# DLRM tower kernel: activation waits in the top MLP's PSUM evacuation, and the gather queue's slot handshake

A Trainium2 kernel in raw Bass, reviewed for correctness before it was run.

## The reference

~~~python
import numpy as np
import jax
import jax.numpy as jnp
def _softmax(x, axis=-1):
    return jax.nn.softmax(x, axis=axis)
def _gelu(x):
    return jax.nn.gelu(x, approximate=True)
def _silu(x):
    return jax.nn.silu(x)
def _sigmoid(x):
    return jax.nn.sigmoid(x)
def _layernorm(x, axis=-1, eps=1e-05):
    m = jnp.mean(x, axis=axis, keepdims=True)
    v = jnp.var(x, axis=axis, keepdims=True)
    return (x - m) / jnp.sqrt(v + eps)
def _scatter_add(tgt, idx, src, axis=0):
    return tgt.at[idx].add(src)
def _segment_sum(src, seg, n):
    return jax.ops.segment_sum(src, seg, n)
kernel_name = 'mk_dlrm_tower_d1_rec_r8_5143cf'
def setup_inputs(seed: int=0):
    np.random.seed(seed)
    _w = jnp.asarray
    def _rec_inputs():
        import jax
        import jax.numpy as jnp
        _tk = jax.random.key(seed)
        dense_ctx = jax.random.normal(jax.random.fold_in(_tk, 190), (2048, 16), jnp.float32)
        ids = jnp.stack([jax.random.randint(jax.random.fold_in(_tk, 200 + f), (2048,), 0, v, jnp.int32) for f, v in enumerate([12500, 125000, 1250, 1250, 125000, 12500, 1000, 12500, 1000, 1250, 12500, 125000, 1000, 12500, 12500, 1250, 1250, 1000, 12500, 12500, 125000, 1000, 1000, 1250, 1000, 1250])], axis=1)
        tbl_0 = 0.05 * jax.random.normal(jax.random.fold_in(_tk, 500 + 0), (12500, 32), jnp.float32)
        tbl_1 = 0.05 * jax.random.normal(jax.random.fold_in(_tk, 500 + 1), (125000, 32), jnp.float32)
        tbl_2 = 0.05 * jax.random.normal(jax.random.fold_in(_tk, 500 + 2), (1250, 32), jnp.float32)
        tbl_3 = 0.05 * jax.random.normal(jax.random.fold_in(_tk, 500 + 3), (1250, 32), jnp.float32)
        tbl_4 = 0.05 * jax.random.normal(jax.random.fold_in(_tk, 500 + 4), (125000, 32), jnp.float32)
        tbl_5 = 0.05 * jax.random.normal(jax.random.fold_in(_tk, 500 + 5), (12500, 32), jnp.float32)
        tbl_6 = 0.05 * jax.random.normal(jax.random.fold_in(_tk, 500 + 6), (1000, 32), jnp.float32)
        tbl_7 = 0.05 * jax.random.normal(jax.random.fold_in(_tk, 500 + 7), (12500, 32), jnp.float32)
        tbl_8 = 0.05 * jax.random.normal(jax.random.fold_in(_tk, 500 + 8), (1000, 32), jnp.float32)
        tbl_9 = 0.05 * jax.random.normal(jax.random.fold_in(_tk, 500 + 9), (1250, 32), jnp.float32)
        tbl_10 = 0.05 * jax.random.normal(jax.random.fold_in(_tk, 500 + 10), (12500, 32), jnp.float32)
        tbl_11 = 0.05 * jax.random.normal(jax.random.fold_in(_tk, 500 + 11), (125000, 32), jnp.float32)
        tbl_12 = 0.05 * jax.random.normal(jax.random.fold_in(_tk, 500 + 12), (1000, 32), jnp.float32)
        tbl_13 = 0.05 * jax.random.normal(jax.random.fold_in(_tk, 500 + 13), (12500, 32), jnp.float32)
        tbl_14 = 0.05 * jax.random.normal(jax.random.fold_in(_tk, 500 + 14), (12500, 32), jnp.float32)
        tbl_15 = 0.05 * jax.random.normal(jax.random.fold_in(_tk, 500 + 15), (1250, 32), jnp.float32)
        tbl_16 = 0.05 * jax.random.normal(jax.random.fold_in(_tk, 500 + 16), (1250, 32), jnp.float32)
        tbl_17 = 0.05 * jax.random.normal(jax.random.fold_in(_tk, 500 + 17), (1000, 32), jnp.float32)
        tbl_18 = 0.05 * jax.random.normal(jax.random.fold_in(_tk, 500 + 18), (12500, 32), jnp.float32)
        tbl_19 = 0.05 * jax.random.normal(jax.random.fold_in(_tk, 500 + 19), (12500, 32), jnp.float32)
        tbl_20 = 0.05 * jax.random.normal(jax.random.fold_in(_tk, 500 + 20), (125000, 32), jnp.float32)
        tbl_21 = 0.05 * jax.random.normal(jax.random.fold_in(_tk, 500 + 21), (1000, 32), jnp.float32)
        tbl_22 = 0.05 * jax.random.normal(jax.random.fold_in(_tk, 500 + 22), (1000, 32), jnp.float32)
        tbl_23 = 0.05 * jax.random.normal(jax.random.fold_in(_tk, 500 + 23), (1250, 32), jnp.float32)
        tbl_24 = 0.05 * jax.random.normal(jax.random.fold_in(_tk, 500 + 24), (1000, 32), jnp.float32)
        tbl_25 = 0.05 * jax.random.normal(jax.random.fold_in(_tk, 500 + 25), (1250, 32), jnp.float32)
        _rk = jax.random.fold_in(_tk, 7)
        W_top1 = 0.0606339 * jax.random.normal(jax.random.fold_in(_tk, 801), (272, 512), jnp.float32)
        W_top2 = 0.0441942 * jax.random.normal(jax.random.fold_in(_tk, 802), (512, 256), jnp.float32)
        W_top3 = 0.0625 * jax.random.normal(jax.random.fold_in(_tk, 803), (256, 1), jnp.float32)
        b_top1 = jnp.zeros((512,), jnp.float32)
        b_top2 = jnp.zeros((256,), jnp.float32)
        return (dense_ctx, ids, tbl_0, tbl_1, tbl_2, tbl_3, tbl_4, tbl_5, tbl_6, tbl_7, tbl_8, tbl_9, tbl_10, tbl_11, tbl_12, tbl_13, tbl_14, tbl_15, tbl_16, tbl_17, tbl_18, tbl_19, tbl_20, tbl_21, tbl_22, tbl_23, tbl_24, tbl_25, W_top1, b_top1, W_top2, b_top2, W_top3)
    dense_ctx, ids, tbl_0, tbl_1, tbl_2, tbl_3, tbl_4, tbl_5, tbl_6, tbl_7, tbl_8, tbl_9, tbl_10, tbl_11, tbl_12, tbl_13, tbl_14, tbl_15, tbl_16, tbl_17, tbl_18, tbl_19, tbl_20, tbl_21, tbl_22, tbl_23, tbl_24, tbl_25, W_top1, b_top1, W_top2, b_top2, W_top3 = _rec_inputs()
    def _L0_rec_setup():
        import jax, jax.numpy as jnp
        import numpy as np
        M_FIELDS = 26
        H1 = 128
        H2 = 128
        BATCH = 256
        EMB_K = 32
        def _cin_layer(x_prev, x0, W, b):
            return jnp.einsum('bik,bjk,hij->bhk', x_prev, x0, W) + b[None, :, None]
        key = jax.random.key(seed)
        k0, k1, k2, k3, k4 = jax.random.split(key, 5)
        inputs = jax.random.normal(k0, (BATCH, M_FIELDS, EMB_K), dtype=jnp.float32)
        W1 = jax.random.normal(k1, (H1, M_FIELDS, M_FIELDS), dtype=jnp.float32) * 0.05
        b1 = jax.random.normal(k2, (H1,), dtype=jnp.float32) * 0.05
        W2 = jax.random.normal(k3, (H2, H1, M_FIELDS), dtype=jnp.float32) * 0.05
        b2 = jax.random.normal(k4, (H2,), dtype=jnp.float32) * 0.05
        return {'inputs': inputs, 'W1': W1, 'b1': b1, 'W2': W2, 'b2': b2}
    _L0_rec_all = _L0_rec_setup()
    _L0_rec_in = {k: v for k, v in _L0_rec_all.items() if k in ('W1', 'b1', 'W2', 'b2')}
    del _L0_rec_all
    return {'dense_ctx': dense_ctx, 'ids': ids, 'tbl_0': tbl_0, 'tbl_1': tbl_1, 'tbl_2': tbl_2, 'tbl_3': tbl_3, 'tbl_4': tbl_4, 'tbl_5': tbl_5, 'tbl_6': tbl_6, 'tbl_7': tbl_7, 'tbl_8': tbl_8, 'tbl_9': tbl_9, 'tbl_10': tbl_10, 'tbl_11': tbl_11, 'tbl_12': tbl_12, 'tbl_13': tbl_13, 'tbl_14': tbl_14, 'tbl_15': tbl_15, 'tbl_16': tbl_16, 'tbl_17': tbl_17, 'tbl_18': tbl_18, 'tbl_19': tbl_19, 'tbl_20': tbl_20, 'tbl_21': tbl_21, 'tbl_22': tbl_22, 'tbl_23': tbl_23, 'tbl_24': tbl_24, 'tbl_25': tbl_25, 'W_top1': W_top1, 'b_top1': b_top1, 'W_top2': W_top2, 'b_top2': b_top2, 'W_top3': W_top3, 'L0_rec_W1': _L0_rec_in['W1'], 'L0_rec_b1': _L0_rec_in['b1'], 'L0_rec_W2': _L0_rec_in['W2'], 'L0_rec_b2': _L0_rec_in['b2']}
def reference(dense_ctx, ids, tbl_0, tbl_1, tbl_2, tbl_3, tbl_4, tbl_5, tbl_6, tbl_7, tbl_8, tbl_9, tbl_10, tbl_11, tbl_12, tbl_13, tbl_14, tbl_15, tbl_16, tbl_17, tbl_18, tbl_19, tbl_20, tbl_21, tbl_22, tbl_23, tbl_24, tbl_25, W_top1, b_top1, W_top2, b_top2, W_top3, L0_rec_W1, L0_rec_b1, L0_rec_W2, L0_rec_b2):
    import jax
    import jax.numpy as jnp
    def _L0_rec_ref(inputs, W1, b1, W2, b2):
        import jax, jax.numpy as jnp
        import numpy as np
        M_FIELDS = 26
        H1 = 128
        H2 = 128
        BATCH = 256
        EMB_K = 32
        def _cin_layer(x_prev, x0, W, b):
            return jnp.einsum('bik,bjk,hij->bhk', x_prev, x0, W) + b[None, :, None]
        x1 = _cin_layer(inputs, inputs, W1, b1)
        x2 = _cin_layer(x1, inputs, W2, b2)
        res = jnp.concatenate([x1, x2], axis=1)
        return jnp.sum(res, axis=-1)
    e = jnp.stack([tbl_0[ids[:, 0]], tbl_1[ids[:, 1]], tbl_2[ids[:, 2]], tbl_3[ids[:, 3]], tbl_4[ids[:, 4]], tbl_5[ids[:, 5]], tbl_6[ids[:, 6]], tbl_7[ids[:, 7]], tbl_8[ids[:, 8]], tbl_9[ids[:, 9]], tbl_10[ids[:, 10]], tbl_11[ids[:, 11]], tbl_12[ids[:, 12]], tbl_13[ids[:, 13]], tbl_14[ids[:, 14]], tbl_15[ids[:, 15]], tbl_16[ids[:, 16]], tbl_17[ids[:, 17]], tbl_18[ids[:, 18]], tbl_19[ids[:, 19]], tbl_20[ids[:, 20]], tbl_21[ids[:, 21]], tbl_22[ids[:, 22]], tbl_23[ids[:, 23]], tbl_24[ids[:, 24]], tbl_25[ids[:, 25]]], axis=1)
    z = _L0_rec_ref(e, L0_rec_W1, L0_rec_b1, L0_rec_W2, L0_rec_b2)
    z = z.reshape(z.shape[0], -1)
    h = jnp.concatenate([z, dense_ctx], axis=1)
    h = jnp.maximum(h @ W_top1 + b_top1, 0.0)
    h = jnp.maximum(h @ W_top2 + b_top2, 0.0)
    y = h @ W_top3
    return y
_drawn_inputs = setup_inputs
def setup_inputs(seed=0):
    import zlib
    import numpy as np
    out = dict(_drawn_inputs(seed))
    spreads = {'b_top1': (0.0, 2.0), 'b_top2': (0.0, 0.8)}
    factors = {'tbl_0': 8.0,
     'tbl_1': 8.0,
     'tbl_2': 8.0,
     'tbl_3': 8.0,
     'tbl_4': 8.0,
     'tbl_5': 8.0,
     'tbl_6': 8.0,
     'tbl_7': 8.0,
     'tbl_8': 8.0,
     'tbl_9': 8.0,
     'tbl_10': 8.0,
     'tbl_11': 8.0,
     'tbl_12': 8.0,
     'tbl_13': 8.0,
     'tbl_14': 8.0,
     'tbl_15': 8.0,
     'tbl_16': 8.0,
     'tbl_17': 8.0,
     'tbl_18': 8.0,
     'tbl_19': 8.0,
     'tbl_20': 8.0,
     'tbl_21': 7.832,
     'tbl_22': 8.0,
     'tbl_23': 8.0,
     'tbl_24': 8.0,
     'tbl_25': 8.0,
     'L0_rec_W1': 8.0,
     'L0_rec_W2': 4.286,
     'dense_ctx': 6.194}
    for name, (base, spread) in spreads.items():
        noise = np.random.default_rng([zlib.crc32(name.encode()), seed]).standard_normal(out[name].shape)
        drawn = base * np.exp(spread * noise) if base else spread * noise
        out[name] = jnp.asarray(drawn.astype(out[name].dtype))
    for name, factor in factors.items():
        out[name] = (out[name] * factor).astype(out[name].dtype)
    return out
~~~

## The kernel before

This version failed with a data race:

~~~text
PsumBankConflict: PSUM bank conflict (core 0): Activation READ(psH0) and the earlier PE WRITE(psH0) both use PSUM bank 5, partitions 0-31, and nothing orders them: the earlier instruction is PE instruction #416 and engine Activation is only synchronized with PE instructions through #414. Two engines may not access one 2048-byte PSUM bank within the same 32-partition quadrant at the same time, reads included and whether or not their bytes overlap (here partitions 0-127 on PE and 0-127 on Activation): the bank is one single-ported RAM per partition and the hardware does not arbitrate. On trn2 the NEFF runs to completion and NRT reports TRAINIUM_NC_ERROR_TYPE_PSUM_COLLISION (NRT_EXEC_COMPLETED_WITH_ERR, code 1004), a colliding read can return corrupted data and a colliding Activation or DVE write is mostly dropped; measured for every pairing of a PE write, an Activation read or write and a DVE read or write in one block, clean across quadrants and across banks. Order the two with a semaphore wait, or put them on different banks. (neuron-cc's scheduler fences such pairs, in a pass concourse does not run; Tile serializes the accesses to each PSUM bank.)
Prior Instruction I-1450 :  PE Matmult out=[dt.float32@psH0_set+256:[[512, 128], [1, 256]]] in=[dt.float32@Dbuf_set+13056:[[17602, 128], [1, 256]], dt.float32@wt1_set+640:[[1536, 128], [1, 128]]] start_tensor_calc=False stop_tensor_calc=False tile_size=(128, 128) tile_position=(0, 0) 
[cut]
~~~

~~~python
from contextlib import ExitStack
import concourse.bass as bass
from concourse import mybir
F32 = mybir.dt.float32
I32 = mybir.dt.int32
ALU = mybir.AluOpType
ACT = mybir.ActivationFunctionType
def tri(n):
    return n * (n + 1) // 2
def build_dlrm_tower(nc, t):
    B, F = t["ids"].shape
    K = t["tbl_0"].shape[1]
    H = t["W1"].shape[0]
    DC = t["denseT"].shape[0]
    N1 = t["W_top1"].shape[1]
    N2 = t["W_top2"].shape[1]
    Q = 128 // K
    TILE = 128
    GR = TILE // Q
    HG = GR // 2
    CT = 2
    CB = CT * TILE
    CHUNKS = B // CB
    QUAD = 4
    QT = GR // QUAD
    QC = CT * QT
    QH = HG // QUAD
    FH = F // 2
    LOW = 4
    NP = F + 1
    CONST = FH
    HI = tri(FH) - tri(LOW)
    ROW_AHI = FH + 1
    ROW_ALO = ROW_AHI + HI
    ROW_BLO = ROW_ALO + tri(LOW)
    ROW_BHI = ROW_BLO + tri(LOW)
    ROWS = ROW_BHI + HI
    Y_ROWS = ROW_BHI
    X_ROWS = ROWS - ROW_ALO
    COLS = NP - LOW
    W1N = F * F + 1
    CU = -(-FH // 4)
    UY, UZ_Y, UX = 0, COLS, COLS + 1
    UZ_X, UZ_C = UX + COLS, UX + COLS + 1
    UNITS = UZ_C + CU
    def pos(f):
        return f if f < FH else f + 1
    def block(half, q):
        return (0, q, q) if half == 0 else (F - 1 - q, F - 1, F - 1 - q)
    def row(half, q):
        if half == 0:
            return ROW_ALO + tri(q) if q < LOW else ROW_AHI + tri(q) - tri(LOW)
        return ROW_BLO + tri(q) if q < LOW else ROW_BHI + tri(q) - tri(LOW)
    with ExitStack() as ctx:
        def sb(name, shape, dt=F32):
            return ctx.enter_context(nc.sbuf_tensor(name, shape, dt))
        def bank(name):
            return ctx.enter_context(nc.psum_tensor(name, [128, 512], F32))
        def sem(name):
            return ctx.enter_context(nc.semaphore(name))
        idx = sb("idx", [128, CT, F], I32)
        emb = sb("emb", [128, CT, NP, K])
        embT = sb("embT", [128, CT, NP, GR])
        P = sb("P", [128, 2, HG, ROWS])
        M = sb("M", [128, 2, HG, Q, NP])
        wz = sb("wz", [128, UNITS, H])
        w1 = sb("w1", [128, F, F])
        w1s = sb("w1s", [128, W1N])
        w2t = sb("w2t", [128, F, H])
        b12 = sb("b12", [128, 2])
        ident = sb("ident", [128, 128])
        wt1 = sb("wt1", [128, 3, N1])
        wt2 = sb("wt2", [128, N1 // 128, N2])
        wt3 = sb("wt3", [128, N2 // 128])
        bt = sb("bt", [128, N1 // 128 + N2 // 128])
        dense = sb("dense", [DC, B])
        yrow = sb("yrow", [1, B])
        Dbuf = sb("Dbuf", [128, F * W1N])
        D = Dbuf[:, :].rearrange("h (x c) -> h x c", x=F)
        D4 = D[:, :, 0:F * F].rearrange("h x (y z) -> h x y z", y=F)
        TN = COLS * CB
        TY = Dbuf[:, 0:TN].rearrange("p (j b) -> p j b", j=COLS)
        TX = Dbuf[:, TN:2 * TN].rearrange("p (j b) -> p j b", j=COLS)
        o = 2 * TN
        TC = Dbuf[:, o:o + CU * CB].rearrange("p (u b) -> p u b", u=CU)
        o += CU * CB
        zs = Dbuf[:, o:o + 2 * CB].rearrange("p (z b) -> p z b", z=2)
        o += 2 * CB
        h1 = Dbuf[:, o:o + N1 // 128 * CB].rearrange("p (m b) -> p m b", b=CB)
        o += N1 // 128 * CB
        h2 = Dbuf[:, o:o + N2 // 128 * CB].rearrange("p (m b) -> p m b", b=CB)
        assert o + N2 // 128 * CB <= F * W1N
        stY = sb("stY", [128, COLS + 1, Y_ROWS])
        XN = (COLS + 1) * X_ROWS
        w2flat = w2t[:, :, :].rearrange("i x h -> i (x h)")
        stX = w2flat[:, 0:XN].rearrange("h (u r) -> h u r", u=COLS + 1)
        stC = w2flat[:, XN:XN + CU * 128].rearrange("h (u r) -> h u r", u=CU)
        assert XN + CU * 128 <= F * H
        psT = [bank(f"psT{i}") for i in range(4)]
        psZ = bank("psZ")
        psH = [bank(f"psH{i}") for i in range(2)]
        psO = bank("psO")
        w_in = sem("w_in")
        mlp_in = sem("mlp_in")
        idx_in = [sem(f"idx_in{i}") for i in range(CT)]
        gathered = [sem(f"gathered{i}") for i in range(CT)]
        ones_set = sem("ones_set")
        ident_in = sem("ident_in")
        transposed = sem("transposed")
        prepared = sem("prepared")
        moments = sem("moments")
        kept = sem("kept")
        crossed = sem("crossed")
        z_done = sem("z_done")
        z_kept = sem("z_kept")
        h1_done = sem("h1_done")
        h1_kept = sem("h1_kept")
        h2_done = sem("h2_done")
        h2_kept = sem("h2_kept")
        y_done = sem("y_done")
        y_kept = sem("y_kept")
        stored = sem("stored")
        w1_sym = sem("w1_sym")
        d_done = sem("d_done")
        d_kept = sem("d_kept")
        st_step = sem("st_step")
        wz_done = sem("wz_done")
        wz_kept = sem("wz_kept")
        cross_zero = sem("cross_zero")
        staged = {}
        block_ = ctx.enter_context(nc.Block())
        DH = -(-W1N // 2)
        wz_sets = []
        for stage, unit, n, rows in ((stY, UY, COLS + 1, Y_ROWS), (stX, UX, COLS + 1, X_ROWS), (stC, UZ_C, CU, 128)):
            wz_sets += [(stage, a, unit + a, min(4, n - a), rows) for a in range(0, n, 4)]
        Y_SETS = -(-(COLS + 1) // 4)
        @block_.sync
        def _(sp):
            for i in range(CT):
                sp.dma_start(idx[:, i, :], t["ids"][i * TILE:(i + 1) * TILE, :]).then_inc(idx_in[i], 16)
            sp.dma_start(w1[:, :, :], t["W1"]).then_inc(w_in, 16)
            sp.dma_start(b12[:, :], t["b12"]).then_inc(w_in, 16)
            sp.dma_start(w2t[:, :, :], t["W2t"]).then_inc(w_in, 16)
            sp.dma_start(ident[:, :], t["ident"]).then_inc(ident_in, 16)
            sp.dma_start(wt1[:, 0:2, :], t["W_top1"][0:2 * H, :].rearrange("(c p) n -> p c n", p=H)).then_inc(mlp_in, 16)
            sp.dma_start(wt1[0:DC, 2, :], t["W_top1"][2 * H:2 * H + DC, :]).then_inc(mlp_in, 16)
            sp.dma_start(wt2[:, :, :], t["W_top2"].rearrange("(c p) n -> p c n", p=128)).then_inc(mlp_in, 16)
            sp.dma_start(wt3[:, :], t["W_top3p"]).then_inc(mlp_in, 16)
            sp.dma_start(bt[:, :], t["b_top"]).then_inc(mlp_in, 16)
            sp.dma_start(dense[:, :], t["denseT"]).then_inc(mlp_in, 16)
            with sp.Fori(0, CHUNKS - 1) as c:
                for i in range(CT):
                    sp.wait_ge(gathered[i], c * (16 * F) + 16 * F)
                    sp.dma_start(idx[:, i, :],
                                 t["ids"][bass.ds(c * CB + (CB + i * TILE), TILE), :]).then_inc(idx_in[i], 16)
            sp.wait_ge(y_kept, CHUNKS)
            sp.dma_start(t["y"], yrow[:, :]).then_inc(stored, 16)
            sp.wait_ge(stored, 16)
        @block_.gpsimd
        def _(pool):
            def gather(c, first):
                for i in range(CT):
                    if not first:
                        pool.wait_ge(idx_in[i], 16 * c + 16)
                        pool.wait_ge(transposed, CT * c - (CT - 1 - i))
                    pool.wait_ge(idx_in[i], 16)
                    for f in range(F):
                        pool.indirect_dma_start(
                            out=emb[:, i, pos(f), :], out_offset=None, in_=t[f"tbl_{f}"],
                            in_offset=bass.IndirectOffsetOnAxis(ap=idx[:, i, f:f + 1], axis=0),
                        ).then_inc(gathered[i], 16)
            gather(0, True)
            with pool.Fori(1, CHUNKS) as c:
                gather(c, False)
        @block_.vector
        def _(dve):
            steps = [0]
            def step(ins):
                steps[0] += 1
                ins.then_inc(st_step, 1)
            def settle():
                dve.wait_ge(st_step, steps[0])
            nc.vector.memset(emb[:, :, CONST, :], 1.0).then_inc(ones_set, 1)
            step(nc.vector.memset(M[:, :, :, :, :], 0.0))
            step(nc.vector.memset(stY[:, :, :], 0.0))
            settle()
            dve.wait_ge(w_in, 48)
            ws3 = w1s[:, 0:F * F].rearrange("i (y z) -> i y z", y=F)
            step(nc.vector.tensor_tensor(ws3, w1[:, :, :], w1[:, :, :].rearrange("i y z -> i z y"), ALU.add))
            settle()
            diag = slice(0, F * F, F + 1)
            w1flat = w1[:, :, :].rearrange("i y z -> i (y z)")
            step(nc.vector.tensor_copy(w1s[:, diag], w1flat[:, diag]))
            nc.vector.tensor_copy(w1s[:, F * F:W1N], b12[:, 0:1]).then_inc(w1_sym, 1)
            settle()
            def fill(stage, r0, half, q, f0, f1, unit0, own):
                lo, hi, s = block(half, q)
                r = row(half, q) - r0
                a, b = (s + 1, f1) if half == 0 else (f0, s - 1)
                if not own:
                    a, b = f0, f1
                n = hi - lo + 1
                if own:
                    step(nc.vector.tensor_copy(stage[:, unit0 + s - f0, r:r + n], D4[:, s, s, lo:hi + 1]))
                if b >= a:
                    step(nc.vector.tensor_tensor(stage[:, unit0 + a - f0:unit0 + b + 1 - f0, r:r + n],
                                                 D4[:, a:b + 1, s, lo:hi + 1], D4[:, s, a:b + 1, lo:hi + 1], ALU.add))
                if q > 0:
                    third.append((stage, unit0, f0, (min(a, s), max(b, s)) if own else (a, b), half, s, lo, hi, r))
            def fill_third():
                settle()
                for stage, unit0, f0, (a, b), half, s, lo, hi, r in third:
                    lo2, hi2, r2 = (lo, hi - 1, r) if half == 0 else (lo + 1, hi, r + 1)
                    out = stage[:, unit0 + a - f0:unit0 + b + 1 - f0, r2:r2 + hi2 - lo2 + 1]
                    step(nc.vector.tensor_tensor(out, out, D4[:, lo2:hi2 + 1, s, a:b + 1].rearrange("h p j -> h j p"),
                                                 ALU.add))
                third.clear()
            def tile_of(c, i, first):
                dve.wait_ge(gathered[i], c * (16 * F) + 16 * F)
                if first and i == 0:
                    dve.wait_ge(ones_set, 1)
                nc.vector.transpose(embT[:, i, :, :].rearrange("p a b -> p (a b)"),
                                    emb[:, i, :, :].rearrange("p a b -> p (a b)")).then_inc(transposed, 1)
                dve.wait_ge(transposed, c * CT + i + 1)
                for hf in range(2):
                    n = i * 2 + hf
                    if not (first and n < 2):
                        dve.wait_ge(moments, QC * c + QH * (n - 1))
                    g0, g1 = hf * HG, hf * HG + HG
                    nc.vector.tensor_copy(P[:, hf, :, 0:FH + 1],
                                          embT[:, i, 0:FH + 1, g0:g1].rearrange("p f r -> p r f"))
                    for q4 in range(Q):
                        s = slice(32 * q4, 32 * q4 + 32)
                        nc.vector.tensor_copy(M[s, hf, :, q4, :],
                                              embT[s, i, :, g0:g1].rearrange("p f r -> p r f"))
                    for half in range(2):
                        for q in range(FH):
                            lo, hi, s = (pos(x) for x in block(half, q))
                            n = hi - lo + 1
                            r = row(half, q)
                            last = nc.vector.tensor_tensor(
                                P[:, hf, :, r:r + n], embT[:, i, lo:hi + 1, g0:g1].rearrange("p f r -> p r f"),
                                embT[:, i, s:s + 1, g0:g1].rearrange("p f r -> p r f").to_broadcast([128, HG, n]),
                                ALU.mult)
                    last.then_inc(prepared, 1)
            def cross(c):
                dve.wait_ge(kept, QC * c + QC)
                if isinstance(c, int):
                    dve.wait_ge(cross_zero, 1)
                for m in range(4):
                    n = len(range(m, FH, 4))
                    j = CONST + 1 - LOW + m
                    ins = nc.vector.tensor_copy(TC[32 * m:32 * m + FH + 1, 0:n, :],
                                                TY[0:FH + 1, j:j + 4 * (n - 1) + 1:4, :])
                ins.then_inc(crossed, 1)
            tile_of(0, 0, True)
            third = []
            dve.wait_ge(d_kept, 2 * F)
            uB = CONST + 1 - LOW
            for q in range(FH):
                fill(stY, 0, 0, q, FH, F - 1, uB, False)
                if q >= LOW:
                    fill(stY, 0, 0, q, LOW, FH - 1, 0, True)
                else:
                    fill(stY, 0, 1, q, FH, F - 1, uB, True)
            fill_third()
            step(nc.vector.tensor_copy(stY[:, uB:COLS, CONST], D[:, FH:F, F * F]))
            step(nc.vector.tensor_copy(stY[:, CONST - LOW, 0:FH], D[:, 0:FH, F * F]))
            step(nc.vector.tensor_copy(stY[:, CONST - LOW, CONST:CONST + 1], b12[:, 1:2]))
            step(nc.vector.tensor_copy(stY[:, COLS, CONST:CONST + 1], b12[:, 0:1]))
            for q in range(FH):
                r = row(0, q)
                step(nc.vector.tensor_copy(stY[:, COLS, r:r + q + 1], ws3[:, q, 0:q + 1]))
            settle()
            staged["Y"] = steps[0]
            step(nc.vector.memset(w2flat[:, 0:XN + CU * 128], 0.0))
            settle()
            for q in range(FH):
                fill(stX, ROW_ALO, 1, q, 0, FH - 1, 0, False)
                if q >= LOW:
                    fill(stX, ROW_ALO, 1, q, FH, F - 1 - LOW, CONST + 1, True)
                else:
                    fill(stX, ROW_ALO, 0, q, 0, FH - 1, 0, True)
            fill_third()
            for q in range(FH):
                lo, hi, s = block(1, q)
                r = row(1, q) - ROW_ALO
                step(nc.vector.tensor_copy(stX[:, COLS, r:r + q + 1], ws3[:, s, lo:hi + 1]))
            for m in range(4):
                n = len(range(m, FH, 4))
                step(nc.vector.tensor_copy(stC[:, 0:n, 32 * m:32 * m + FH],
                                           ws3[:, FH + m:FH + m + 4 * (n - 1) + 1:4, 0:FH]))
            settle()
            staged["X"] = steps[0]
            nc.vector.memset(TC[:, :, :], 0.0).then_inc(cross_zero, 1)
            tile_of(0, 1, True)
            cross(0)
            with dve.Fori(1, CHUNKS) as c:
                for i in range(CT):
                    tile_of(c, i, False)
                cross(c)
        @block_.tensor
        def _(pe):
            pe.wait_ge(w_in, 48)
            pe.wait_ge(w1_sym, 1)
            for d in range(2 * F):
                x, c0, c1 = d // 2, d % 2 * DH, min(d % 2 * DH + DH, W1N)
                if d >= 4:
                    pe.wait_ge(d_kept, d - 3)
                nc.tensor.matmul(psT[d % 4][:, 0:c1 - c0], w2t[:, x, :], w1s[:, c0:c1],
                                 start=True, stop=True).then_inc(d_done, 1)
            pe.wait_ge(ident_in, 16)
            for n, (stage, a, _, units, rows) in enumerate(wz_sets):
                pe.wait_ge(st_step, staged["Y" if n < Y_SETS else "X"])
                if n >= 2:
                    pe.wait_ge(wz_kept, n - 1)
                for k in range(units):
                    last = nc.tensor.transpose(psH[n % 2][0:rows, k * H:k * H + H], stage[:, a + k, :], ident[:, :])
                last.then_inc(wz_done, 1)
            def moments_of(c):
                for n in range(2 * CT):
                    pe.wait_ge(prepared, 2 * CT * c + n + 1)
                    for m in range(QH):
                        k = n * QH + m
                        if not (isinstance(c, int) and k < 2):
                            pe.wait_ge(kept, QC * c + k - 1)
                        for g in range(QUAD):
                            r = m * QUAD + g
                            cols = slice(g * Q * COLS, (g + 1) * Q * COLS)
                            nc.tensor.matmul(psT[k % 2][0:Y_ROWS, cols], P[:, n % 2, r, 0:Y_ROWS],
                                             M[:, n % 2, r, :, LOW:NP], start=True, stop=True)
                            last = nc.tensor.matmul(psT[2 + k % 2][0:X_ROWS, cols], P[:, n % 2, r, ROW_ALO:ROWS],
                                                    M[:, n % 2, r, :, 0:COLS], start=True, stop=True)
                        last.then_inc(moments, 1)
            z2_units = [(UY + u, Y_ROWS, TY[0:Y_ROWS, u, :]) for u in range(COLS)]
            z2_units += [(UX + u, X_ROWS, TX[0:X_ROWS, u, :]) for u in range(COLS) if u != CONST]
            z1_units = [(UZ_Y, Y_ROWS, TY[0:Y_ROWS, CONST - LOW, :]), (UZ_X, X_ROWS, TX[0:X_ROWS, CONST, :])]
            z1_units += [(UZ_C + u, 128, TC[:, u, :]) for u in range(CU)]
            def contract(out, units, part, parts):
                n0, n1 = len(units) * part // parts, len(units) * (part + 1) // parts
                for n in range(n0, n1):
                    unit, rows, rhs = units[n]
                    last = nc.tensor.matmul(out, wz[0:rows, unit, :], rhs, start=(n == 0), stop=(n == len(units) - 1))
                return last
            def z2_of(c, part):
                if part == 0:
                    pe.wait_ge(kept, QC * c + QC)
                contract(psZ[:, CB:2 * CB], z2_units, part, 2)
            def z1_of(c):
                pe.wait_ge(crossed, c + 1)
                contract(psZ[:, 0:CB], z1_units, 0, 1).then_inc(z_done, 1)
            def layer1(c):
                pe.wait_ge(z_kept, c + 1)
                if not (isinstance(c, int) and c == 0):
                    pe.wait_ge(h2_kept, N2 // 128 * c)
                for m in range(N1 // 128):
                    out = psH[m // 2][:, m % 2 * CB:m % 2 * CB + CB]
                    cols = slice(m * 128, m * 128 + 128)
                    nc.tensor.matmul(out, wt1[:, 0, cols], zs[:, 0, :], start=True, stop=False)
                    nc.tensor.matmul(out, wt1[:, 1, cols], zs[:, 1, :], start=False, stop=False)
                    nc.tensor.matmul(out, wt1[0:DC, 2, cols], dense[:, bass.ds(c * CB, CB)],
                                     start=False, stop=True).then_inc(h1_done, 1)
            def layer2(c):
                for m in range(N2 // 128):
                    for k in range(N1 // 128):
                        if m == 0:
                            pe.wait_ge(h1_kept, N1 // 128 * c + max(k + 1, 2))
                        last = nc.tensor.matmul(psH[0][:, m * CB:m * CB + CB], wt2[:, k, m * 128:m * 128 + 128],
                                                h1[:, k, :], start=(k == 0), stop=(k == N1 // 128 - 1))
                    last.then_inc(h2_done, 1)
            def layer3(c):
                pe.wait_ge(h2_kept, N2 // 128 * c + N2 // 128)
                if not (isinstance(c, int) and c == 0):
                    pe.wait_ge(y_kept, c)
                for k in range(N2 // 128):
                    last = nc.tensor.matmul(psO[0:1, 0:CB], wt3[:, k:k + 1], h2[:, k, :],
                                            start=(k == 0), stop=(k == N2 // 128 - 1))
                last.then_inc(y_done, 1)
            pe.wait_ge(d_kept, 2 * F)
            pe.wait_ge(wz_kept, len(wz_sets))
            pe.wait_ge(mlp_in, 6 * 16)
            moments_of(0)
            z2_of(0, 0)
            z2_of(0, 1)
            z1_of(0)
            def round_(c, before):
                moments_of(c)
                layer1(before)
                z2_of(c, 0)
                layer2(before)
                z2_of(c, 1)
                layer3(before)
                z1_of(c)
            round_(1, 0)
            with pe.Fori(2, CHUNKS) as c:
                round_(c, c - 1)
            layer1(CHUNKS - 1)
            layer2(CHUNKS - 1)
            layer3(CHUNKS - 1)
        @block_.scalar
        def _(act):
            for d in range(2 * F):
                x, c0, c1 = d // 2, d % 2 * DH, min(d % 2 * DH + DH, W1N)
                act.wait_ge(d_done, d + 1)
                nc.scalar.activation(D[:, x, c0:c1], psT[d % 4][:, 0:c1 - c0], ACT.Copy).then_inc(d_kept, 1)
            for n, (_, _, unit, units, rows) in enumerate(wz_sets):
                act.wait_ge(wz_done, n + 1)
                nc.scalar.activation(wz[0:rows, unit:unit + units, :],
                                     psH[n % 2][0:rows, 0:units * H].rearrange("p (u h) -> p u h", h=H),
                                     ACT.Copy).then_inc(wz_kept, 1)
            def keep_moments(c):
                for k in range(QC):
                    act.wait_ge(moments, QC * c + k + 1)
                    b = slice(k * QUAD * Q, (k + 1) * QUAD * Q)
                    for rows, out, ps in ((Y_ROWS, TY, psT[k % 2]), (X_ROWS, TX, psT[2 + k % 2])):
                        last = nc.scalar.activation(
                            out[0:rows, :, b], ps[0:rows, 0:QUAD * Q * COLS].rearrange("p (x j) -> p j x", j=COLS),
                            ACT.Copy)
                    last.then_inc(kept, 1)
            def keep_z(c):
                act.wait_ge(z_done, c + 1)
                nc.scalar.activation(zs[:, :, :], psZ[:, :].rearrange("p (z b) -> p z b", z=2),
                                     ACT.Copy).then_inc(z_kept, 1)
            def keep_mlp(c):
                for m in range(N1 // 128):
                    act.wait_ge(h1_done, N1 // 128 * c + m + 1)
                    nc.scalar.activation(h1[:, m, :], psH[m // 2][:, m % 2 * CB:m % 2 * CB + CB], ACT.Relu,
                                         bias=bt[:, m:m + 1]).then_inc(h1_kept, 1)
                for m in range(N2 // 128):
                    act.wait_ge(h2_done, N2 // 128 * c + m + 1)
                    nc.scalar.activation(h2[:, m, :], psH[0][:, m * CB:m * CB + CB], ACT.Relu,
                                         bias=bt[:, N1 // 128 + m:N1 // 128 + m + 1]).then_inc(h2_kept, 1)
                act.wait_ge(y_done, c + 1)
                nc.scalar.activation(
                    yrow[0:1, bass.ds(c * CB, CB)].rearrange("o (t q r) -> o t r q", t=CT, q=Q),
                    psO[0:1, 0:CB].rearrange("o (t r q) -> o t r q", t=CT, q=Q), ACT.Copy).then_inc(y_kept, 1)
            act.wait_ge(mlp_in, 6 * 16)
            act.wait_ge(st_step, staged["X"])
            keep_moments(0)
            keep_z(0)
            with act.Fori(1, CHUNKS) as c:
                keep_moments(c)
                keep_mlp(c - 1)
                keep_z(c)
            keep_mlp(CHUNKS - 1)
def kernel(**inputs):
    import numpy as np
    import concourse.bacc as bacc
    from concourse.bass_utils import run_bass_kernel_spmd
    B, F = inputs["ids"].shape
    K = inputs["tbl_0"].shape[1]
    Q, GR = 128 // K, 128 // (128 // K)
    a = {f"tbl_{f}": inputs[f"tbl_{f}"] for f in range(F)}
    a["ids"] = inputs["ids"]
    a["denseT"] = inputs["dense_ctx"].reshape(B // 128, Q, GR, -1).transpose(3, 0, 2, 1).reshape(-1, B)
    a["W1"] = inputs["L0_rec_W1"]
    a["W2t"] = inputs["L0_rec_W2"].transpose(1, 2, 0)
    a["b12"] = np.stack([inputs["L0_rec_b1"], inputs["L0_rec_b2"]], axis=1)
    a["W_top1"] = inputs["W_top1"]
    a["W_top2"] = inputs["W_top2"]
    a["W_top3p"] = inputs["W_top3"].reshape(-1, 128).T
    a["b_top"] = np.concatenate([inputs["b_top1"].reshape(-1, 128), inputs["b_top2"].reshape(-1, 128)]).T
    a["ident"] = np.eye(128, dtype=np.float32)
    a = {k: np.ascontiguousarray(v) for k, v in a.items()}
    nc = bacc.Bacc("TRN2", target_bir_lowering=False, num_devices=1)
    t = {k: nc.dram_tensor(f"in_{k}", v.shape, mybir.dt.from_np(v.dtype), kind="ExternalInput").ap()
         for k, v in a.items()}
    t["y"] = nc.dram_tensor("out_y", (1, B), F32, kind="ExternalOutput").ap()
    build_dlrm_tower(nc, t)
    r = run_bass_kernel_spmd(nc, [{f"in_{k}": v for k, v in a.items()}], core_ids=[0])
    return r.results[0]["out_y"].reshape(B, 1)
~~~

## The change

The change orders the top MLP's PSUM traffic by bank. The scalar engine starts reading `psH0` or `psH1` only after the tensor engine has finished both 256-column halves of that bank, for layer 1 and for layer 2. In the gather loop the redundant constant wait on `idx_in` is replaced by an increment of a new semaphore, `slot_free`. That increment stands between the two register-valued waits and the indirect DMAs, and the constant wait remains only for the first chunk.

~~~diff
--- before.py
+++ after.py
@@ -103,8 +103,9 @@
         w_in = sem("w_in")
         mlp_in = sem("mlp_in")
         idx_in = [sem(f"idx_in{i}") for i in range(CT)]
         gathered = [sem(f"gathered{i}") for i in range(CT)]
+        slot_free = sem("slot_free")
         ones_set = sem("ones_set")
         ident_in = sem("ident_in")
         transposed = sem("transposed")
         prepared = sem("prepared")
@@ -162,9 +163,11 @@
                 for i in range(CT):
                     if not first:
                         pool.wait_ge(idx_in[i], 16 * c + 16)
                         pool.wait_ge(transposed, CT * c - (CT - 1 - i))
-                    pool.wait_ge(idx_in[i], 16)
+                        pool.sem_inc(slot_free, 1)
+                    else:
+                        pool.wait_ge(idx_in[i], 16)
                     for f in range(F):
                         pool.indirect_dma_start(
                             out=emb[:, i, pos(f), :], out_offset=None, in_=t[f"tbl_{f}"],
                             in_offset=bass.IndirectOffsetOnAxis(ap=idx[:, i, f:f + 1], axis=0),
@@ -422,13 +425,13 @@
                 nc.scalar.activation(zs[:, :, :], psZ[:, :].rearrange("p (z b) -> p z b", z=2),
                                      ACT.Copy).then_inc(z_kept, 1)
             def keep_mlp(c):
                 for m in range(N1 // 128):
-                    act.wait_ge(h1_done, N1 // 128 * c + m + 1)
+                    act.wait_ge(h1_done, N1 // 128 * c + m // 2 * 2 + 2)
                     nc.scalar.activation(h1[:, m, :], psH[m // 2][:, m % 2 * CB:m % 2 * CB + CB], ACT.Relu,
                                          bias=bt[:, m:m + 1]).then_inc(h1_kept, 1)
+                act.wait_ge(h2_done, N2 // 128 * c + N2 // 128)
                 for m in range(N2 // 128):
-                    act.wait_ge(h2_done, N2 // 128 * c + m + 1)
                     nc.scalar.activation(h2[:, m, :], psH[0][:, m * CB:m * CB + CB], ACT.Relu,
                                          bias=bt[:, N1 // 128 + m:N1 // 128 + m + 1]).then_inc(h2_kept, 1)
                 act.wait_ge(y_done, c + 1)
                 nc.scalar.activation(
~~~

## The check

The check is the build for the chip, then a run in the instruction-level simulator with its race detector on. The run must end, and the outputs must be finite and agree with the reference within bounds. The ways it can end:

A. it passes
B. a data race: two accesses to the same memory (SBUF, PSUM or DRAM) that nothing orders, a PSUM bank conflict among them
C. a semaphore race: a wait that different increments can meet, or an increment or clear that is not ordered with a wait and can change what the wait sees
D. deadlock or hang: instructions wait on each other for ever, whether the build finds the cycle, the simulator stops, or the run times out
E. NaN or inf turns up in an output or on the way
F. wrong values: finite, but they differ from the reference by more than the check allows
G. a read of memory that was never written or still holds another tile's data, or an access out of bounds
H. the build refuses the kernel: no space, an operand or instruction that the hardware rules do not allow, or a check of the builder such as low-precision accumulation
I. the chip stops the program with an error

## The review, before the run

Sizes: CHUNKS=8, CB=256, QC=16, QH=4, N1/128=4, N2/128=2. PSUM holds four `psT`, `psZ`, two `psH` and `psO`, which is exactly eight banks.

**psH0/psH1, layer 1.** PE writes m=0,1 into `psH0` and m=2,3 into `psH1`. ACT now waits `N1 // 128 * c + m // 2 * 2 + 2`, which gives 4c+2, 4c+2, 4c+4, 4c+4. Each bank is therefore complete before its first read, which closes the reported conflict.

**psH0, layer 2.** PE's first write waits `h1_kept` at `4c + max(k + 1, 2)`, so both `psH0` reads are finished. ACT may still be reading `psH1`, which is a different bank. For k=2 and k=3 the wait is 4c+3 and 4c+4, which also covers the `h1` operand. ACT then waits `h2_done` ≥ 2c+2 before either read, so the m=1 writes no longer overlap the m=0 read.

**psH reuse.** `layer1(c)` waits `h2_kept` ≥ 2c, which is every layer 2 read of the previous chunk. The `psH1` reads were covered earlier by `h1_kept`.

**Cycles.** The later waits could deadlock if PE needed `h1_kept` between m=0 and m=1 or between m=2 and m=3, or `h2_kept` between the two layer 2 groups. It needs neither. PE's round runs moments(c), layer1(c-1), z2, layer2, z2, layer3, z1. ACT runs keep_moments(c), keep_mlp(c-1), keep_z(c). Every wait points at work earlier in the other queue.

**psZ.** `z2_of(c, 0)` follows `layer1(c-1)`, which waited `z_kept` ≥ c. The z1 group's start clears bits over the whole bank, but the z2 group has already ended. ACT reads only after `z_done`.

**psT.** PE waits `kept` ≥ 16c+k-1, which is step k-2 of the same bank pair. **psO** is guarded by `y_kept` ≥ c.

**TY, TX, TC, zs, h1, h2 in Dbuf.** The views end at column 14848 of 17602. `keep_moments(c)` overwrites TY after `keep_z(c-1)` saw `z_done`, and PE reached that only after `crossed`. The `cross(c)` write to TC is ordered through `kept`. `h1` and `h2` are rewritten only after `h2_done` and `y_done` of the previous chunk.

**P and M.** DVE waits `moments` ≥ 16c+4(n-1), which is exactly the end of half n-2.

**emb and idx.** Chunk c waits `transposed` ≥ 2c-1 for slot 0 and 2c for slot 1, which is tile (c-1, i). `gathered[i]` counts 26·16=416 per chunk and is always awaited in full. SP reloads `idx` after that count.

**slot_free.** Pool alone increments it, 14 times, and nothing waits on it. The removed wait `idx_in[i] >= 16` was implied by `16 * c + 16`, and the first chunk keeps it under `else`. Pool issues in order, so the two dynamic waits still precede the DMAs. This is the place deserving least trust: its protection is only program order, and the build must accept `pool.sem_inc` in a register loop.

**Arithmetic.** Coefficients for i≠s are `D4[f,s,i] + D4[s,f,i] + D4[i,s,f]`. For f=s they are `D4[s,s,i] + D4[i,s,s]`. The four own/cross fills cover each unordered triple once. `stC` and TC carry the 13×13 cross pairs. The constant column against the constant row gives K=32, so the biases are scaled correctly. Output order (t, r, q) matches both `denseT` and the `yrow` rearrange.

**Uninitialised reads.** `M`, `stY`, the `w2flat` views and TC are zeroed. The constant column of `emb` is set to 1. All 196 rows of P are written.

**Space.** SBUF use is about 202 KiB per partition, below the roughly 208 KiB usable.

**Numerics.** All operands are fp32, and sums are only reordered.

Chances: A 0.85, B 0.05, C 0.03, D 0.02, E 0.01, F 0.02, G 0.005, H 0.01, I 0.005.

Forecast: A

## The result

The version passed the check.

## Why

The run before the change decides the main point. The message names an Activation read of `psH0` against a PE write at `psH0_set+256`, with Activation synchronized only through PE #414. The PE operands fix the place. `wt1_set+640` is row block 1, columns 128 to 255. `Dbuf_set+13056` is `zs[:, 1, :]`, since `zs` starts at 12800. So the write is the second matmul of layer 1, m=1, in the right half of `psH0`. The old wait `N1 // 128 * c + m + 1` released the m=0 read after the m=0 group, while that group's neighbour was being written. Different columns do not help, because the conflict is by bank and quadrant.

**Layer 1.** The new wait `N1 // 128 * c + m // 2 * 2 + 2` asks for 4c+2, 4c+2, 4c+4, 4c+4. Both halves of a bank are finished before either is read. A slip to `m + 2` would ask 4c+5 for m=3. Only 4c+4 increments exist before PE reaches `layer2`, which itself waits for `h1_kept` of 4c+4, so neither engine could go on (not run).

**From layer 1 to layer 2 in psH0.** PE's `max(k + 1, 2)` holds its first layer 2 write until both `psH0` reads are complete. With `k + 1` alone, PE could write the left half while Activation reads the right half, which is the same conflict with the roles turned round (not run).

**Layer 2.** `act.wait_ge(h2_done, N2 // 128 * c + N2 // 128)` stands before the loop, so both groups are complete before the first read. The old `m + 1` left the layer 1 pattern here too. The earlier run stopped at layer 1 and never reported it, so that a conflict would have followed is a reading of the code.

**Next chunk.** `pe.wait_ge(h2_kept, N2 // 128 * c)` keeps `layer1(c)` from writing `psH0` until both layer 2 reads of the previous chunk are done. The `psH1` reads of the previous chunk were already covered by that chunk's last `h1_kept` wait, a count of 4c when the new chunk is c.

**No cycle from the later waits.** In code order PE issues all four layer 1 groups without an `h1_kept` wait among them, and both layer 2 groups without an `h2_kept` wait between them. Activation's larger counts therefore ask for nothing that PE holds back.

**The gather queue.** `idx_in[i]` must reach 16c+16, and `transposed` must reach 2c-1 for slot 0 or 2c for slot 1, before the 26 DMAs of a slot. The constant wait of 16 was weaker than 16c+16, so dropping it from the loop loses no ordering. Readers of `emb` wait for the full 416 increments per chunk, never for a part. `slot_free` gets 14 increments from Pool alone and no engine waits on it, so no dependency rests on it.

**Unsettled.** The PSUM waits and the gather edit were run only together. No run shows what the gather edit does alone, or whether the increment of `slot_free` changes anything. The pass gives no error margin against the reference.

## On a chip

No chip run is shown. The Trainium skill's page "PSUM — Partial Sum Buffer" measures bank collisions between PE and Activation on silicon, and the code's waits now keep the two apart in `psH0` and `psH1`; that the chip's fp32 results and the 16-way completion counts of the indirect DMAs behave as simulated is shown by no run here.

## The review in hindsight

The forecast was right. The deciding step was to write out the new layer 1 counts, 4c+2, 4c+2, 4c+4, 4c+4, against which bank each `m` uses. The review then asked whether the later waits could close a cycle: "Every wait points at work earlier in the other queue." It also followed the same bank through layer 2 and into the next chunk, which a fix for one reported line could have left open.

One phrase can be misread. Under `slot_free` the review says of this place in the gather loop that "its protection is only program order". The semaphore itself protects nothing, as no engine waits on it, which the review also states. The slots are protected by the two register-valued waits, which Pool's program order puts before the DMAs. The review also summarised the fill coefficients without working one triple through with numbers, so that part rests more on the run than on the review.

## What to carry to other kernels

When a PSUM conflict is reported between one engine's read and another's write, order the two by bank and 32-partition quadrant, not by column: the read of one half must be ordered against the write of the other half, or the halves must lie in different banks or different quadrants. Look for the same pattern at every other use of that bank, because the first report ends the run and hides the rest. When a wait is raised to cover a whole bank, check that the producer can reach the new count without needing anything that the waiter signals only after that wait. A constant wait beside a larger wait on the same engine and the same monotone semaphore adds no order; check which wait carries the order before removing one.
